# A change to a kernel

A Trainium2 kernel in raw Bass. Each change is traced through the code before it is run; then its result is given, and at the end why.

## The inputs

From the reference program:

~~~python
kernel_name = 'mk_prb_d1_jaxref_r4_0d889c'
_drawn_inputs = setup_inputs
def setup_inputs(seed: int=0):
    np.random.seed(seed)
    _w = jnp.asarray
    def _L0_attn_setup():
        import jax, jax.numpy as jnp
        import numpy as np
        B, S, E, H = (2, 512, 512, 16)
        NOPE, ROPE, VD = (128, 64, 128)
        QH = NOPE + ROPE
        LORA = 128
        ROPE_THETA = 10000.0
        EPS = 1e-06
        def _rope(xp, cos, sin):
            d2 = xp.shape[-1] // 2
            x1, x2 = (xp[..., :d2], xp[..., d2:])
            return jnp.concatenate([x1 * cos - x2 * sin, x2 * cos + x1 * sin], axis=-1)
        key = jax.random.key(seed)
        ks = jax.random.split(key, 5)
        sd = lambda n: 1.0 / np.sqrt(n)
        return {'x': jax.random.normal(ks[0], (B, S, E), jnp.float32), 'wq': jax.random.normal(ks[1], (E, H * QH), jnp.float32) * sd(E), 'wkv_a': jax.random.normal(ks[2], (E, LORA + ROPE), jnp.float32) * sd(E), 'wkv_b': jax.random.normal(ks[3], (LORA, H * (NOPE + VD)), jnp.float32) * sd(LORA), 'wo': jax.random.normal(ks[4], (H * VD, E), jnp.float32) * sd(H * VD), 'kv_norm_scale': jnp.ones((LORA,), jnp.float32)}
    _L0_attn_in = _L0_attn_setup()
    def _L0_ffn_setup():
        import math
        import jax, jax.numpy as jnp
        import numpy as np
        DIM = 512
        RANK = 8
        B, T = (4, 1024)
        def _orthogonal(key, n):
            a = jax.random.normal(key, (n, n), dtype=jnp.float32)
            q, r = jnp.linalg.qr(a)
            q = q * jnp.sign(jnp.diagonal(r))[None, :]
            return q
        key = jax.random.key(seed)
        kx, kf = jax.random.split(key)
        x = jax.random.normal(kx, (B, T, DIM), dtype=jnp.float32)
        fkeys = jax.random.split(kf, RANK)
        factors = jnp.stack([_orthogonal(fkeys[r], DIM) * (r + 1) ** (-0.5) for r in range(RANK)])
        bias = jnp.zeros((DIM,), dtype=jnp.float32)
        return {'x': x, 'factors': factors, 'bias': bias}
    _L0_ffn_in = _L0_ffn_setup()
    _d = {'L0_attn_x': _L0_attn_in['x'], 'L0_attn_wq': _L0_attn_in['wq'], 'L0_attn_wkv_a': _L0_attn_in['wkv_a'], 'L0_attn_wkv_b': _L0_attn_in['wkv_b'], 'L0_attn_wo': _L0_attn_in['wo'], 'L0_attn_kv_norm_scale': _L0_attn_in['kv_norm_scale'], 'L0_ffn_factors': _L0_ffn_in['factors'], 'L0_ffn_bias': _L0_ffn_in['bias']}
    _x0 = _d['L0_attn_x']
    _d['L0_attn_x'] = jax.random.normal(jax.random.fold_in(jax.random.key(seed), 1), (1, 2048, 512), dtype=_x0.dtype)
    del _x0
    return _d
def setup_inputs(seed=0):
    import zlib
    import numpy as np
    out = dict(_drawn_inputs(seed))
    spreads = {'L0_attn_kv_norm_scale': (1.0, 0.2), 'L0_ffn_bias': (0.0, 0.1)}
    factors = {}
    for name, (base, spread) in spreads.items():
        noise = np.random.default_rng([zlib.crc32(name.encode()), seed]).standard_normal(out[name].shape)
        drawn = base * np.exp(spread * noise) if base else spread * noise
        out[name] = jnp.asarray(drawn.astype(out[name].dtype))
    for name, factor in factors.items():
        out[name] = (out[name] * factor).astype(out[name].dtype)
    return out
~~~

## The kernel

This version passes the check below. Parts that the changes do not touch are left out, as marked.

~~~python
from contextlib import ExitStack
import numpy as np
import concourse.bass as bass
from concourse import mybir
F32, F32R = mybir.dt.float32, mybir.dt.float32r
F16, BF16 = mybir.dt.float16, mybir.dt.bfloat16
ALU = mybir.AluOpType
ACT = mybir.ActivationFunctionType
AX_X = mybir.AxisListType.X
P = 128
S, E, H = 2048, 512, 16
NOPE, ROPE, VD, LORA, RANK = 128, 64, 128, 128, 8
QH, HALF = NOPE + ROPE, ROPE // 2
CH = 512
NT, NC, KE, QT = S // P, S // CH, E // P, CH // P
NP = NT // 2
SCALE = QH ** -0.5
NEG = -1.0e30
XS, VS, KS, WS, PS, BACK = 2.0 ** 10, 2.0 ** 12, 2.0 ** 8, 2.0 ** 15, 2.0 ** 15, 2.0 ** -14
RS = XS * WS * BACK
HEADROOM = float(np.log(PS))
TINY = 1.0e-30
ROOT, FOURTH = float(0x5F3759DF), float(0x2FA00000)
I32 = mybir.dt.int32
NF = RANK * KE
ORDER = (3, 2, 1, 0)
NU = NC * H
PAIRS = tuple(QT * c // 2 + n for c in (ORDER[0],) + tuple(range(NC - 1)) for n in range(QT // 2))
FFN = tuple(QT * c + t for c in ORDER for t in range(QT))
FFN_UNITS = (H - 4,) + tuple(k * H + 4 for k in range(1, NC))
ADDS = NF - KE
SQUARED = 1 + ADDS // QT
SBANKS, OB, MB = 4, 4, 5
MBANKS = 3
NEX, NST = 4, 8
def chunk(i):
    return ORDER[i // H]
def tile(n):
    return 2 * PAIRS[n // 2] + n % 2
def both(p):
    return slice(2 * PAIRS[p], 2 * PAIRS[p] + 2)
def pieces(c, r):
    w = [CH] * c + [(r + 1) * P]
    if c and r == 0:
        w[c - 1:] = [CH - P, 2 * P]
    return [(sum(w[:p]), n) for p, n in enumerate(w)]
GTILES = tuple(range(3, 14, 2))
FIRST = [sum(QT * (chunk(m) + 1) for m in range(i)) for i in range(NU + 1)]
PIECES = FIRST[NU]
def piece(i, r, p):
    return FIRST[i] + r * (chunk(i) + 1) + p
def shrink(c):
    return 2.0 ** -(24 + (0, 1, 2, 2)[c])
def score_bank(n):
    return n % (SBANKS + 1) if n < FIRST[1] else (n + 1) % SBANKS
def bank_before(n):
    return max(m for m in range(max(0, n - SBANKS - 1), n) if score_bank(m) == score_bank(n))
def rows_done(R):
    i, r = divmod(R, QT)
    return piece(i, r, chunk(i)) + 1
def pe_at(e):
    return (e - 1, 0) if e % H == 0 else (e - 2, 3)
def value_tiles(i, r):
    if not 1 <= i <= NU or i == NU - 2:
        return range(0)
    n = QT * (chunk(i - 1) + 1)
    c = chunk(i) if i < NU else 0
    cuts = (0, n, n, n, n) if i == NU else (0, 0, 0, 0, n) if c == 0 else (0, 0, 0, n // 2, n) if c == 1 else (0, 0, n // 3, 2 * n // 3, n)
    return range(cuts[r], cuts[r + 1])
def fills(i, r):
    out = []
    if i == 0:
        out += [[("tq", 1), ("tkv", 1), ("sq1", 2)], [("wabs", 1), ("nrm", 2), ("wpe", 2)],
                [("tq", 2), ("tkv", 2), ("q", 1), ("wpe_low", 2)], [("wabs", 2)]][r]
    if r == 0:
        if 1 <= i < NU - 1:
            out.append(("q", i + 1))
        if 1 <= i <= H:
            out.append(("nv", i - 1))
        if i == SQUARED + 1:
            out.append(("nf", 0))
        if i and i % 2 == 0 and i + 2 < H:
            out.append(("nrm", i + 2))
    if i == NU and r == 0:
        out.append(("pv", (i - 1, value_tiles(i, r))))
    if i == NU - 1 and r == 3:
        out.append(("pv", (i - 2, range(QT * (chunk(i - 2) + 1)))))
        out += [("out", (i - 3) * QT + t) for t in range(QT // 2, 2 * QT)]
        out += [("den", i - 1), ("den", i)]
    elif i == NU - 2 and r == 3:
        out += [("out", (i - 2) * QT + t) for t in range(QT // 2)]
    elif 2 <= i and i not in (NU - 2, NU - 1):
        out.append(("out", (i - 2) * QT + r))
    if r == 0:
        if i % 2 and i + 2 < H:
# ... lines 96 to 101 stand in the diff
        if i and i % 2 == 0 and i + 2 < H:
            out += [("wpe", i + 2), ("tq", i + 2)]
# ... lines 104 to 110 stand in the diff
            out.append(("parts", i + 1))
        if i % 2 and i + 3 < H:
            out += [("sk", i + 3), ("sqp", i + 3)]
    if r == 2 and i and i % 2 == 0 and i + 2 < H:
        out.append(("wpe_low", i + 2))
    for e in range(2, NU, 2):
        if (i, r) == pe_at(e):
            out.append(("pe", e))
    if value_tiles(i, r) and i < NU:
        out.append(("pv", (i - 1, value_tiles(i, r))))
    if r == 2:
        if 1 <= i <= H:
            out.append(("wvo", i - 1))
        if i and i + 2 < H:
            out.append(("wabs", i + 2))
        if i + 1 < (NC - 1) * H and (i + 1) % H == 0:
            out.append(("parts", i + 1))
        if i % 2 and i + 3 < H:
            out += [("sq0", i + 3), ("sqk", i + 3)]
        if 4 <= i + 3 <= H + 2:
            out.append(("sv", i + 3))
    if r == 3:
        if 1 <= i < H:
            out.append(("den", i - 1))
        if i < H:
            out += [("sqv", i), ("sqo", i)]
        if i % 2 and i + 3 < H:
            out.append(("sq1", i + 3))
    if 1 <= i < SQUARED:
        out.append(("fac", KE + (i - 1) * QT + r))
    for n, kind in enumerate(("sqf", None, "ffh", "ffl")):
        if i == SQUARED + n and kind:
            out.append((kind, r))
    for k in range(NC):
        if i == (k * H + 1 if k else 0):
            out.append(("bias", k * QT + r))
    return out
IN_BANKS = ("q", "pe", "tkv", "wvo", "tq", "wabs", "out", "ffn")
SOON = {"nv": 0, "nf": 1, "out": 2, "tq": 3, "q": 4, "nrm": 5}
def bank_order():
    pre = []
    for t in range(NT + 8):
        if t < NT:
            pre.append(("xt", t))
        if t == 1:
            pre.append(("na", 0))
        if t % 2 == 0 and 0 <= t - 8 < NT:
            pre.append(("kT", t // 2 - 4))
        if t == 7:
            pre.append(("nrm", 0))
        if t == 11:
            pre += [("tq", 0), ("tkv", 0)]
        if t == 12:
            pre.append(("pe", 0))
        if t == 14:
            pre.append(("wabs", 0))
        if t == NT + 1:
            pre.append(("q", 0))
    body = [k for i in range(NU + 2) for r in range(QT) for k in fills(i, r) if k[0] in IN_BANKS or k == ("nrm", 2)]
    return pre, body
def build(nc, x, wq, wkv_a, wkv_b, wo, kvs, factors, bias, rope_t, rope_n, out):
    ctx = ExitStack()
    with ctx:
        def sb(name, shape, dt):
            return ctx.enter_context(nc.sbuf_tensor(name, shape, dt))
        kTh = sb("kTh", [P, S], F16)
        kTl = sb("kTl", [P, S], F16)
        kRh = sb("kRh", [P, S], F16)
        kRl = sb("kRl", [P, S], F16)
        vH = sb("vH", [P, NT, LORA], F16)
        vL = sb("vL", [P, NT, LORA], F16)
        xT = sb("xT", [P, 2, KE, CH], F16)
        acc = sb("acc", [P, 2, QT, E], F32)
        st = sb("st", [P, NST, QT, 2, P], F16)
        ex = sb("ex", [P, NEX, CH], F32)
        wA = sb("wA", [P, 2, 2, E], F16)
        wP = sb("wP", [P, 2, E], F16)
        wa = sb("wa", [P, 2, KE, QH], F16)
        wX = sb("wX", [P, 2, E], F16)
        wKV = sb("wKV", [P, 2, 2 * P], F16)
# ... lines 191 to 233 left out
            bias_sb = stage_one.enter_context(nc.sbuf_tensor("bias_all", [P, E], F32))
# ... lines 235 to 238 left out
        wV = sb("wV", [P, 2, 2, E], F16)
# ... lines 240 to 243 left out
        with nc.sbuf_tensor("early", [P, 2, 4, 2, KE, CH], F16) as region:
            early = [region[:, 0, 0, :, :, :], region[:, 0, 1, :, :, :], region[:, 1, 3, :, :, :]]
# ... lines 246 to 255 left out
        names = [
# ... lines 257 to 266 left out
            "g_zero", "g_const", "g_xn", "g_sk", "g_sv", "g_fac", "g_bias", "g_rot", "g_parts", "g_pL", "g_kk", "g_vH", "g_vL",
# ... lines 268 to 290 left out
        def x_part(c, hl):
            return (xT if c == ORDER[0] else early[c])[:, hl, :, :]
# ... lines 293 to 542 left out
                        fill(kind, n)
        @block.scalar
        def _(e):
            def normalize(t):
                e.wait_ge(z["v_nmr"], t // 2 + 1)
                if t >= NEX:
                    e.wait_ge(z["p_xt"], t - NEX + 1)
                e.activation(xn[:, t % NEX, :], x_in(tile(t)), ACT.Identity, bias=rstd[:, 2, t:t + 1],
                             scale=rstd[:, 1, t:t + 1]).then_inc(z["a_xn"], 1)
            def norm_scale(p2):
                ts = slice(2 * p2, 2 * p2 + 2)
                e.wait_ge(z["v_var"], p2 + 1)
                e.activation(rstd[:, 0, ts], mv[:, ts, 1], ACT.Sqrt, bias=eps[:, 0:1],
                             scale=XS ** -2).then_inc(z["a_sd"], 1)
            def latent(p2):
                b = latent_bank(p2)
                ts = slice(2 * p2, 2 * p2 + 2)
                e.wait_ge(z["p_kva"], 2 * p2 + 2)
                for i in range(2):
                    n = 2 * p2 + i
                    if n:
                        e.wait_ge(z["a_sq"], n)
                    e.activation(junk[:, 0:LORA], b[:, i, 0:LORA], ACT.Square,
                                 accum_out=ssq[:, 0, n:n + 1]).then_inc(z["a_sq"], 1)
                e.wait_ge(z["a_sq"], 2 * p2 + 2)
                e.activation(ssq[:, 1, ts], ssq[:, 0, ts], ACT.Sqrt, bias=lat[:, 1:2],
                             scale=VS ** -2 / LORA).then_inc(z["a_rms"], 1)
            def latent_scale(p2):
                b = latent_bank(p2)
                e.wait_ge(z["v_kva"], p2 + 1)
                if p2 >= 4:
                    e.wait_ge(z["p_kT"], p2 - 3)
                    e.wait_ge(z["g_vL"], p2 - 3)
                for i in range(2):
                    ins = e.activation(kt[p2 % 4][:, i, 0:LORA], b[:, i, 0:LORA], ACT.Identity, bias=eps[:, 2:3],
                                       scale=ssq[:, 2, 2 * p2 + i:2 * p2 + i + 1])
                ins.then_inc(z["a_kk"], 1)
            def keys(p2):
                b = bank(("kT", p2))
                cols = slice(2 * PAIRS[p2] * P, (2 * PAIRS[p2] + 2) * P)
                e.wait_ge(z["p_kT"], p2 + 1)
                e.activation(kTh[:, cols], b[:, 0:2 * P], ACT.Copy, scale=KS / VS)
                e.activation(kRh[:, cols], b[:, 2 * P:4 * P], ACT.Copy).then_inc(z["a_kT"], 1)
            def transpose_x(t):
                e.wait_ge(z["p_xt"], t + 1)
                e.activation(x_tile(tile(t), 0), by4(bank(("xt", t))), ACT.Copy).then_inc(z["a_xt"], 1)
            def square_sum(w, at, total):
                return e.activation(sqr[:, at:at + w.shape[-1]], w, ACT.Square, accum_out=total)
            def squares(kind, i):
                w, at, total, load, loads = {
                    "sqp": (wsp[:, :, :].rearrange("p k n -> p (k n)"), 0, nrm[:, 2:3], "d_wp", 64),
                    "sq0": (wsq[:, 0, :, :].rearrange("p k n -> p (k n)"), E, nrm[:, 0:1], "d_wq0", 16),
                    "sq1": (wsq[:, 1, :, :].rearrange("p k n -> p (k n)"), 2 * E, nrm[:, 1:2], "d_wq1", 16),
                    "sqk": (wsk[:, i % 4:i % 4 + 2, :].rearrange("p a n -> p (a n)"), 3 * E, rows[:, 0:1], "g_sk", 1)}[kind]
                e.wait_ge(z[load], loads * (i // 2 + 1))
                if i:
                    e.wait_ge(z["p_nrm"], i // 2)
                    e.wait_ge(z["a_" + kind], i // 2)
                if i and kind == "sqk":
                    e.wait_ge(z["a_r4"], i // 2)
                square_sum(w, at, total).then_inc(z["a_" + kind], 1)
                if kind == "sqk":
                    e.wait_ge(z["a_sqk"], i // 2 + 1)
                    if i:
                        e.wait_ge(z["a_r8"], i // 2)
                    e.activation(rows[:, 1:2], rows[:, 0:1], ACT.Square).then_inc(z["a_r4"], 1)
                    e.wait_ge(z["a_r4"], i // 2 + 1)
                    e.activation(nrm[:, 3:4], rows[:, 1:2], ACT.Square).then_inc(z["a_r8"], 1)
            def factor_squares(k4):
                e.wait_ge(z["g_fac"], ADDS)
                e.wait_ge(z["a_sq"], NT)
                if k4:
                    e.wait_ge(z["a_sqf"], k4)
                e.activation(junk[:, :], fsum[:, k4, :], ACT.Square, accum_out=nrf[:, k4:k4 + 1]).then_inc(z["a_sqf"], 1)
            def w_pe(i):
                e.wait_ge(z["v_tau"], i // 2 + 1)
                if i:
                    e.wait_ge(z["p_pe"], i // 2)
                    e.wait_ge(z["d_sP"], 16 * (i // 2))
                e.activation(by4(wP[:, 0, :]), wsp[:, :, :], ACT.Identity, bias=eps[:, 2:3],
                             scale=scales[:, i // 2, 4:5]).then_inc(z["a_wpe"], 1)
            def w_o(h):
                e.wait_ge(z["d_wo"], 16 * (h + 1))
                if h >= 2:
                    e.wait_ge(z["p_out"], (h - 1) * QT)
                    e.wait_ge(z[f"d_sV{h % 2}"], 16 * (h // 2))
                e.wait_ge(z["v_vw"], h + 1)
                e.activation(wV[:, h % 2, 0, :], wso[:, :], ACT.Identity, bias=eps[:, 2:3],
                             scale=vsc[:, h, 1:2]).then_inc(z["a_wo"], 1)
            def value_squares(kind, h):
                w, at, n, load, loads = {"sqo": (wso[:, :], 0, E, "d_wo", 16),
                                         "sqv": (wsv[:, (h + 1) % 2, :], E, P, "g_sv", 1)}[kind]
                e.wait_ge(z[load], loads * (h + 1))
                if h:
                    e.wait_ge(z["p_nv"], h)
                    e.wait_ge(z["a_" + kind], h)
                at0 = 0 if kind == "sqv" else 1
                e.activation(sqs[:, at:at + n], w, ACT.Square, accum_out=nv[:, at0:at0 + 1]).then_inc(
                    z["a_" + kind], 1)
            def q_latent(i):
                e.wait_ge(z["p_q"], i + 1)
                e.activation(q[:, i % 2, 0, :], bank(("q", i)), ACT.Copy, scale=BACK).then_inc(z["a_q"], 1)
            def rope_parts(i):
                e.wait_ge(z["g_rot"], i // 2 + 1)
                if i >= 2:
                    e.wait_ge(z["p_s"], FIRST[i - 1])
                e.activation(q[:, i % 2, 2, :], rot[:, 0, :], ACT.Copy).then_inc(z["a_parts"], 1)
            def exps(i, r, p):
                n = piece(i, r, p)
                k0, keys = pieces(chunk(i), r)[p]
                if p == 0:
                    e.wait_ge(z["v_nm"], i * QT + r + 1)
                    if r == 0 and i >= 2:
                        e.wait_ge(z["v_den"], i - 1)
                if n >= NEX:
                    e.wait_ge(z["g_pL"], n - NEX + 1)
                e.activation(ex[:, n % NEX, 0:keys], s_bank(n)[:, 0:keys], ACT.Exp,
                             bias=nm[:, (i * QT + r) % 4:(i * QT + r) % 4 + 1], scale=scales[:, pair(i), 2:3],
                             accum_out=ssum[:, i % 2, r, p:p + 1]).then_inc(z["a_exp"], 1)
            def high_parts(i, r, p):
                n = piece(i, r, p)
                k0, keys = pieces(chunk(i), r)[p]
                if n >= NST:
                    e.wait_ge(*landed(n - NST))
                e.wait_ge(z["a_exp"], n + 1)
                e.activation(stage(n, keys)[:, :, 0, :], ex[:, n % NEX, 0:keys].rearrange("p (t n) -> p t n", n=P),
                             ACT.Copy).then_inc(z["a_pH"], 1)
            def read_output(i):
                e.wait_ge(z["p_pv"], i + 1)
                if i >= 2:
                    e.wait_ge(z["p_out"], (i - 1) * QT)
                e.activation(oT[:, i % 2, 0, :], values_bank(i), ACT.Copy, scale=shrink(chunk(i))).then_inc(z["a_o"], 1)
            def fill(kind, n):
                if kind == "q":
                    q_latent(n)
                elif kind == "parts":
                    rope_parts(n)
                elif kind == "pv":
                    if n[1].stop == QT * (chunk(n[0]) + 1):
                        read_output(n[0])
                elif kind == "wo":
                    w_o(n)
                elif kind == "wpe":
                    w_pe(n)
                elif kind in ("sqp", "sq0", "sq1", "sqk"):
                    squares(kind, n)
                elif kind in ("sqo", "sqv"):
                    value_squares(kind, n)
                elif kind == "sqf":
                    factor_squares(n)
                elif kind == "ffh":
                    factors_high(n)
            def factors_high(k4):
                e.wait_ge(z["v_fsc"], 1)
                e.activation(ff[:, 0, k4, :], fsum[:, k4, :], ACT.Identity, bias=eps[:, 2:3], scale=fsc[:, 1:2]).then_inc(
                    z["a_ff"], 1)
            e.wait_ge(z["g_zero"], 1)
            e.activation(ssq[:, 0, 0:1], eps[:, 0:1], ACT.Sqrt, bias=eps[:, 0:1])
            e.wait_ge(z["g_const"], 1)
            norm_scale(0)
            normalize(0)
            normalize(1)
            transpose_x(0)
            norm_scale(1)
            e.wait_ge(z["d_wa"], 16)
            square_sum(wa_f.rearrange("p k n -> p (k n)"), 0, nra[:, :]).then_inc(z["a_sqa"], 1)
            for t in range(NT + 8):
                if t % 2 and 1 <= (t + 3) // 2 < NP:
                    norm_scale((t + 3) // 2)
                if t % 2 and 0 <= t - 9 < NT:
                    keys((t - 9) // 2)
                if t % 2 == 0 and 0 <= t - 4 < NT:
                    latent((t - 4) // 2)
                if 1 <= t < NT:
                    transpose_x(t)
                if t % 2 == 0 and 0 <= t - 6 < NT:
                    latent_scale((t - 6) // 2)
                if t + 2 < NT and t + 2 not in GTILES:
                    normalize(t + 2)
                if t == 0:
                    e.wait_ge(z["v_lat"], 2)
                    e.activation(wa[:, 0, :, :], wa_f, ACT.Identity, bias=eps[:, 2:3], scale=lat[:, 0:1]).then_inc(
                        z["a_wa"], 1)
                if t == 1:
                    e.wait_ge(z["a_sqa"], 1)
                    squares("sqk", 0)
                if t == 2:
                    squares("sq1", 0)
                if t == 5:
                    squares("sqp", 0)
                if t == 6:
                    squares("sq0", 0)
                if t == 8:
                    w_pe(0)
                if t == NT + 1:
                    rope_parts(0)
                if t == NT + 2:
                    q_latent(0)
            for kind in ("sqk", "sqp", "sq0"):
                squares(kind, 2)
            for i in range(NU + 2):
                for r in range(QT):
                    last = chunk(i) if i < NU else -1
                    soon = last == 0 and r == 3 and i % 2
# ... lines 747 to 753 stand in the diff
                        if p and i:
                            high_parts(i, r, p - 1)
                        if p == (2 if i else 3) and (r < 2 or i == 0):
                            for kind, n in fills(i, r):
                                if kind in early:
                                    fill(kind, n)
                    for kind, n in fills(i, r):
                        if kind in late:
                            fill(kind, n)
                    for p in range(0 if i == 0 else max(last, 0), last + 1):
                        high_parts(i, r, p)
                    for kind, n in fills(i, r):
                        if soon and kind == "pv" and n[0] < NU - 2:
                            continue
                        if last < 2 or (r >= 2 and i) or kind not in early + late:
                            fill(kind, n)
        @block.vector
        def _(e):
            def norm_stats(p2):
                e.wait_ge(z[f"d_x{p2}"], 16)
                for t in range(2 * p2, 2 * p2 + 2):
                    if t == 1:
                        e.wait_ge(z["d_xb"], 16)
                    ins = e.bn_stats(stats[:, t, :], x_in(tile(t)))
                ins.then_inc(z["v_bn"], 1)
                e.wait_ge(z["v_bn"], p2 + 1)
                for t in range(2 * p2, 2 * p2 + 2):
                    ins = e.bn_aggr(mv[:, t, :], stats[:, t, :])
                ins.then_inc(z["v_var"], 1)
            def norm_scale(p2):
                ts = slice(2 * p2, 2 * p2 + 2)
                e.wait_ge(z["a_sd"], p2 + 1)
                e.reciprocal(rstd[:, 1, ts], rstd[:, 0, ts]).then_inc(z["v_rstd"], 1)
                e.wait_ge(z["v_rstd"], p2 + 1)
                e.scalar_tensor_tensor(out=rstd[:, 2, ts], in0=mv[:, ts, 0], scalar=-1.0, in1=rstd[:, 1, ts],
                                       op0=ALU.mult, op1=ALU.mult).then_inc(z["v_nmr"], 1)
            def root(y, n):
                return e.tensor_scalar(y.bitcast(I32), n.bitcast(I32), -0.5, ROOT, ALU.mult, ALU.add)
            def fourth_root(y, n):
                return e.tensor_scalar(y.bitcast(I32), n.bitcast(I32), 0.25, FOURTH, ALU.mult, ALU.add)
            def scale_pair(i):
                t, sc = tot[:, i // 2, :], scales[:, i // 2, :]
                b = norm_sums("nrm", i)
                e.wait_ge(z["p_nrm"], i // 2 + 1)
                e.tensor_reduce(t[:, 0:1], b[:, 0:3], AX_X, ALU.add)
                e.tensor_tensor(t[:, 1:2], b[:, 3:4], tiny[:, :], ALU.max).then_inc(z["v_nrm"], 1)
                e.wait_ge(z["v_nrm"], i // 2 + 1)
                fourth_root(t[:, 2:3], t[:, 1:2]).then_inc(z["v_fourth"], 1)
                e.wait_ge(z["v_fourth"], i // 2 + 1)
                e.tensor_scalar(t[:, 1:2], t[:, 2:3], lat[:, 4:5], None, ALU.add).then_inc(z["v_prod"], 1)
                root(t[:, 3:4], t[:, 0:1])
                e.wait_ge(z["v_prod"], i // 2 + 1)
                root(t[:, 4:5], t[:, 1:2]).then_inc(z["v_root"], 1)
                e.wait_ge(z["v_root"], i // 2 + 1)
                e.tensor_scalar(t[:, 5:6], t[:, 3:4], t[:, 4:5], None, ALU.mult)
                e.tensor_scalar(sc[:, 0:1], t[:, 3:4], WS, None, ALU.mult)
                e.tensor_scalar(sc[:, 1:2], t[:, 4:5], WS, None, ALU.mult).then_inc(z["v_w2"], 1)
                e.wait_ge(z["v_w2"], i // 2 + 1)
                e.reciprocal(t[:, 6:7], t[:, 5:6]).then_inc(z["v_inv"], 1)
                e.tensor_scalar(sc[:, 4:5], t[:, 5:6], lat[:, 5:6], None, ALU.mult).then_inc(z["v_tau"], 1)
                e.wait_ge(z["v_inv"], i // 2 + 1)
                c = SCALE / (WS * XS * BACK * KS)
                e.tensor_scalar(sc[:, 2:3], t[:, 6:7], c, None, ALU.mult)
                e.tensor_scalar(sc[:, 3:4], t[:, 6:7], -c, None, ALU.mult).then_inc(z["v_scale"], 1)
            def scale_value(h):
                t, sc = vtot[:, h, :], vsc[:, h, :]
                e.wait_ge(z["p_nv"], h + 1)
                if h % 2 and h + 3 < H:
                    e.wait_ge(z["p_nrm"], (h + 3) // 2 + 1)
                if h == SQUARED:
                    e.wait_ge(z["p_nf"], 1)
                e.tensor_tensor(t[:, 0:2], norm_sums("nv", h), tiny[:, :].broadcast_to([P, 2]), ALU.max).then_inc(
                    z["v_nv"], 1)
                e.wait_ge(z["v_nv"], h + 1)
                root(t[:, 2:3], t[:, 0:1])
                root(t[:, 3:4], t[:, 1:2]).then_inc(z["v_vroot"], 1)
                e.wait_ge(z["v_vroot"], h + 1)
                e.tensor_scalar(t[:, 4:5], t[:, 2:3], t[:, 3:4], None, ALU.mult)
                e.tensor_scalar(sc[:, 0:1], t[:, 2:3], WS, None, ALU.mult)
                e.tensor_scalar(sc[:, 1:2], t[:, 3:4], WS, None, ALU.mult).then_inc(z["v_vw"], 1)
# ... lines 834 to 875 left out
            def kv_transpose(m):
                b = bank(("tkv", m))
                parts = []
                if m < H:
                    e.wait_ge(z["v_w2"], m // 2 + 1)
                    parts.append((slice(0, P), scales[:, m // 2, 1:2]))
                if m >= 3:
                    e.wait_ge(z["v_vw"], m - 2)
                    parts.append((slice(P, 2 * P), vsc[:, m - 3, 0:1]))
# ... lines 885 to 1014 left out
            def head_output(n):
# ... lines 1016 to 1018 left out
                if i % H == 0:
                    e.wait_ge(z["g_bias"], k * QT + t + 1)
# ... lines 1021 to 1028 left out
            def fill(kind, n):
# ... lines 1030 to 1057 left out
                elif kind == "wo_low":
# ... lines 1059 to 1112 left out
        def _(e):
# ... lines 1114 to 1135 left out
            def add_bias(n):
# ... lines 1137 to 1144 left out
                e.tensor_tensor(a, a, biasb if n < QT else wso[:, :], ALU.add).then_inc(z["g_bias"], 1)
# ... lines 1146 to 1238 left out
        def _(e):
# ... lines 1240 to 1266 left out
            def load_wo(h):
                if h:
                    e.wait_ge(z["v_wo"], h)
                e.dma_start(wso[:, :], wo[h * VD:(h + 1) * VD, :]).then_inc(z["d_wo"], 16)
# ... lines 1271 to 1329 left out
            def store_chunk(c):
                e.wait_ge(z["v_xt"], QT * (c + 2))
                e.dma_start(xT_d[c], early[c].rearrange("p a k n -> p (a k) n")).then_inc(z["d_xTs"], 16)
# ... lines 1333 to 1444 left out
def kernel(L0_attn_x, L0_attn_wq, L0_attn_wkv_a, L0_attn_wkv_b, L0_attn_wo, L0_attn_kv_norm_scale,
# ... lines 1446 to 1449 left out
    arrays = {"x": np.ascontiguousarray(L0_attn_x).reshape(S, E), "wq": L0_attn_wq, "wkv_a": L0_attn_wkv_a,
              "wkv_b": L0_attn_wkv_b, "wo": L0_attn_wo, "kvs": L0_attn_kv_norm_scale,
# ... lines 1452 to 1460 left out
~~~

## The check

Each version is built for the chip and then run in the instruction-level simulator with its race detector on. The run must end, and the outputs must be finite and agree with the reference within bounds. A version can fail by a data race, a semaphore race, a deadlock, NaN or inf, wrong values, a read of memory that it has not written, or a refusal by the build. The simulator fills memory that was never written with NaN and refuses most reads of bytes that still belong to an earlier tile.

## Change 1, to the kernel above

~~~diff
--- before.py
+++ after.py
@@ -96,6 +96,8 @@
             out.append(("tq", i + 2))
         if i // H == NC - 1 and i + 1 < NU and (i + 1) % H:
             out.append(("parts", i + 1))
+        if 1 <= i <= H:
+            out.append(("wo", i - 1))
     if i in FFN_UNITS:
         out.append(("ffn", FFN_UNITS.index(i) * QT + r))
     if r == 1:
@@ -104,7 +106,7 @@
         if i and i + 2 <= H + 2:
             out.append(("tkv", i + 2))
         if 1 <= i <= H:
-            out += [("wo", i - 1), ("wo_low", i - 1)]
+            out.append(("wo_low", i - 1))
         if H <= i < NU - 1:
             out.append(("den", i - 1))
         if i // H < NC - 1 and ((i + 1) % H or i + 1 == (NC - 1) * H):
@@ -747,7 +749,7 @@
                     for kind, n in fills(i, r):
                         if soon and kind == "pv" and n[0] < NU - 2:
                             fill(kind, n)
-                    early = ("q", "wo", "sqv") + (("sq1",) if i == 0 else ())
+                    early = ("q", "sqv") + (("sq1",) if i == 0 else ())
                     late = ("parts",) if last >= 2 and (r < 2 or i == 0) else ()
                     for p in range(last + 1):
                         exps(i, r, p)
~~~

### Trace

1. The diff, hunk by hunk.
 - Hunk 1: in `fills`, inside `if r == 0:`, appends `("wo", i - 1)` for 1 <= i <= H, after "parts".
 - Hunk 2: at r == 1, `("wo", i - 1)` goes and `("wo_low", i - 1)` stays.
 - Hunk 3: in the scalar block, `early` loses "wo", leaving `("q", "sqv")` plus "sq1" at i == 0.
 Touched: the issue place of `w_o(h)` on ScalarE, buffers wV[:, h%2, 0], wso, vsc; semaphores d_wo, p_out, d_sV, v_vw, a_wo. "wo" is not in `IN_BANKS`, so bank order stays.

2. Which engines act on kind "wo"? ScalarE's `fill` has `elif kind == "wo": w_o(n)`. VectorE's fill has `elif kind == "wo_low":`, with neighbours left out. Other engines' handlers are not printed; the name "wo_low" is the vector half.

3. Where does ScalarE issue w_o now? At i in 1..16, r = 0. ORDER = (3,2,1,0), so chunk(i) = 3 for i = 0..15 and chunk(16) = 2; `last` is 3 or 2. `late` is ("parts",) since last >= 2 and r < 2. The final loop runs a kind if `last < 2 or (r >= 2 and i) or kind not in early + late`. With r = 0 and last = 3, "wo" runs only because it is no longer in early. So w_o(i-1) is issued once, after all exps, parts and high_parts of row 0. Previously "wo" was early at r = 1, p = 2, before the exp of piece 2. The move is about half a row or more earlier: from mid row 1 to end of row 0. No duplicate, no loss.

4. Order within the final loop at r = 0: q is early, hence skipped; "out", "nrm" and "nv" have no ScalarE branch; "wpe" is not appended at r = 0 in the printed part (it belongs to the r == 1 group). A "pv" fill for i = 1..15 at r = 0 is range(0,0), so none. At i = 16, chunk 2, cuts[0..1] = 0,0, also none. Thus w_o comes last of row 0, ahead of row 1's exps.

5. Can its waits be met there? `w_o(h)` with h = i-1 waits d_wo >= 16*i; p_out >= (h-1)*4 = (i-2)*4; d_sV; v_vw >= i.
 For p_out: at i = 3, h = 2, it needs 4 "out" groups. Unit 2 issues ("out", 0..3) at r = 0..3, so 4 are done by the end of unit 2's fills, plus unit 3's r = 0 gives (3-2)*4+0 = index 4. The need is only indices 0..3, all in the previous unit. At i = 16 the need is 56, and units 2..15 issue 14*4 = 56. Met before unit 16.

6. v_vw >= i: `scale_value(i-1)` waits p_nv >= i, from ("nv", i-1) at r = 0 of unit i on TensorE. p_nv needs the squares sqv, sqo of head i-1, issued by ScalarE at unit i-1, r = 3: earlier. Also for odd h with h+3 < H, `scale_value` waits p_nrm >= (h+3)//2+1. With h = 1, i = 2: p_nrm >= 3, from ("nrm", 4) at unit 2, r = 0; its squares of pair 4 come from unit 1 (i % 2, i+3 = 4), r = 1..3, again earlier. For h = SQUARED: ADDS = 32-4 = 28, SQUARED = 8, so h = 8 waits p_nf, with ("nf", 0) at i = 9, r = 0; its factor squares are at i = 8. All sources precede unit i on ScalarE.

7. Could TensorE be stuck before nv(i) on something ScalarE issues after w_o? At r = 0 TensorE's q(i+1), nv, nf, nrm, out. Row scores of r = 1 need exps releasing banks; exps of row 0 precede w_o. A `q` bank reuse could need a_q from q_latent, early in row 0, issued before. VectorE must reach scale_value(i-1): its position is omitted, as are its row maxima for row 1. If VectorE placed scale_value after row 1's maximum (v_nm), that needs row 1 scores on TensorE, which need score banks freed by row 0 exps, all issued already. If it placed it after a row 1 reduction consuming row 1 exps, that would close a cycle; v_den(i-1) is per unit, and "den" for i < H sits at r == 3. "SOON" starts with nv: 0, suggesting prompt handling.

8. Loads: `load_wo(h)` waits v_wo >= h, the vector low half of the preceding head, at unit i-1, r = 1. But ScalarE's sqo of head h at unit i-1, r = 3 already waited d_wo >= 16*(h+1), so at w_o the count is met. d_sV: >= 16*(h//2), the spill of wV from two heads ago; issued by another queue after low half of h-2, in unit i-2. Its exact line is left out.

9. Does anything write what w_o reads or read what it writes early? wV[:, h%2, 0] last belonged to h-2: PE reads guarded by p_out, spill by d_sV. wso is overwritten by load_wo(h+1) after v_wo >= h+1; the low half needs wV high, hence a_wo. `add_bias` reads wso for n >= QT, units from 17 on. eps is set early; vsc is guarded by v_vw, after sc writes on one queue; the write of `sc[:, 1:2]`, the part that `w_o` reads, carries the increment.

10. Semaphore values: a_wo increments once per head in head order, so consumers see the same counts.

11. Weighing: riskiest new access is the wV[:, h%2, 0] write half a row sooner, closed by the p_out and d_sV waits. A deadlock through VectorE's omitted position is the remaining doubt. The forecast is a pass.

Verdict before the run: it passes the check (chance of passing: 85 in 100).

### Result

The version failed with a data race.

~~~text
RaceCondition: Single-core race (core 0)
WRITE(wV) without proper synchronization with prior op READ(bias_all) which is Pool instruction #81, but this WRITE is only synchronized with Pool instructions through #79.
Prior Instruction I-21096 :  PL TensorTensor out=[dt.float32@acc_set+1536:[[4096, 128], [1, 512]]] in=[dt.float32@acc_set+1536:[[4096, 128], [1, 512]], dt.float32@bias_all_set:[[512, 128], [1, 512]]] op=AluOpType.add  update:S[s_g_bias]++1
Current Instruction I-11282 : ACT Activation wait:S[s_v_vw]>=1 out=[dt.float16@wV_set:[[2048, 128], [1, 512]]] in=[dt.float32@wso_set:[[512, 128], [1, 512]], dt.float32@eps_set+2:[[3, 128], [1, 1]], dt.float32@vsc_set+1:[[48, 128], [1, 1]], 0] func=ActivationFunctionType.Identity  update:S[s_a_wo]++1
~~~

## Trying a fix

ScalarE's write of wV, waiting for v_vw >= 1, is `w_o(0)`. It can overtake Pool #81, the add that reads bias_all; its acc offset 1536 = 3 * E makes it `add_bias(3)`, the fourth g_bias increment. `bias_sb` is allocated in `stage_one`; that wV reuses its bytes follows from the message. ScalarE is ordered only through Pool #79. Row 0 of unit 1 has pieces 16..19, whose exps wait for g_pL up to 16, all of unit 0. The old place followed exps 20..22 and waits up to 19, which likely covered the add. Hunks 1 and 3 put `w_o(0)` before those waits. A repair must order all four bias adds before this first write; later ScalarE writes follow it in the queue. The wait belongs in `w_o`, where it holds wherever the fill stands.

~~~diff
--- before.py
+++ after.py
@@ -626,4 +626,6 @@
             def w_o(h):
                 e.wait_ge(z["d_wo"], 16 * (h + 1))
+                if h == 0:
+                    e.wait_ge(z["g_bias"], QT)
                 if h >= 2:
                     e.wait_ge(z["p_out"], (h - 1) * QT)
~~~

g_bias reaches QT = 4 only with `add_bias(3)`, so every read of bias_all precedes the write. Later g_bias increments follow the four counted ones on Pool, so the semaphore should not race. The new risk is a cycle, but Pool likely needs nothing from ScalarE past row 0 of unit 1 before that add. The omitted Pool order, and another early tensor that might share wV's bytes, leave some doubt. A pass is expected. Chance of passing: 88 in 100.

The patched version passed the check.

The pass confirms that the wait for QT bias adds in `w_o` orders the reused bytes and brings no deadlock or second race in the simulator; the patched version was not run on a chip. It cures the fault. Every head keeps its new place; only `w_o(0)` gets the added wait on `g_bias`. What covered the old place, and Pool's needs before the add, stay guesses at left-out lines.

## Why change 1 failed

A buffer that takes over the bytes of a scoped one may be written only after the last read of the old one. The old place followed three of row 1's exps, whose waits on Pool likely carried that order; nothing in `w_o(0)` did. By the Trainium skill's page "Trainium Architecture — The Big Picture", unsynchronized concurrent access to the same memory is a real hazard, so a chip could add overwritten bias (not run).

The trace in hindsight. Step 9 went wrong: "Does anything write what w_o reads or read what it writes early?" It took head h-2 as the previous owner of `wV[:, h%2, 0]`, which says nothing for h = 0. It did reach `add_bias`, but only its `wso` branch, "units from 17 on", and passed over `biasb if n < QT`.

The printed code showed `stage_one.enter_context(nc.sbuf_tensor("bias_all", ...))` followed by `wV = sb("wV", ...)`: a scoped buffer ahead of a later allocation, so reuse of its bytes was the question to ask. The waits under `h >= 2` skip the first trip, and neither of the remaining two is on `g_bias`, which the patched version adds.

Step 11's "closed by the p_out and d_sV waits" is false for heads 0 and 1. Step 3's "before the exp of piece 2" is false: the loop calls `exps(i, r, p)` ahead of the early fills, so in units 1 to 15 the move passes three of row 1's four exps, with their waits, and two of its high parts. Step 4's "w_o comes last of row 0" is false for units 8 and 10: `fills` appends "sqf" and "ffh" after "wo" there, and ScalarE runs both. The race does not turn on it.

To carry over. When a write is issued earlier, check its first trip against whatever scoped buffer may have owned the bytes before, and find what orders the write after that buffer's last access: a wait on it, or a chain of waits and queue order that leads back to it. Waits that start at a later trip do not cover the first.
